# A change to a kernel

A Trainium2 kernel in raw Bass for eight cores. Each change is traced through the code before it is run; then its result is given, and at the end why.

## The inputs

The reference program's inputs, by name, type and shape, before any split over the cores:

~~~text
x: float32 [32, 256, 256]
cond_1024: float32 [32, 256]
L0_cond_router_w: float32 [8, 256]
L0_cond_router_t_w: float32 [8, 256]
L0_cond_router_bias: float32 [8]
L0_cond_sw1: float32 [512, 256]
L0_cond_sw3: float32 [512, 256]
L0_cond_sw2: float32 [256, 512]
L0_cond_rw1: float32 [8, 128, 256]
L0_cond_rw2: float32 [8, 256, 128]
L1_cond_Wx: float32 [256, 256]
L1_cond_Wh: float32 [256, 256]
L1_cond_b: float32 [256]
~~~

## The kernel

This version passes the check below. Parts that the changes do not touch are left out, as marked.

~~~python
from contextlib import ExitStack
import concourse.bass as bass
from concourse import mybir
F32 = mybir.dt.float32
F32R = mybir.dt.float32r
F16 = mybir.dt.float16
ALU = mybir.AluOpType
ACT = mybir.ActivationFunctionType
AX = mybir.AxisListType
P = 128
CORES = 8
BATCH, TIME, DIM = 32, 256, 256
SEQS = BATCH // CORES
EXPERTS = 8
HIDDEN_SHARED = 512
KT = DIM // P
STEPS = 64
CHUNKS = TIME // STEPS
TOK = STEPS * SEQS
SHARED = HIDDEN_SHARED // P
BLOCKS = SHARED + EXPERTS
TILES = 2 * SHARED + EXPERTS
EPS = 1e-9
Z_SCALE = 2.0 ** 8
COND = 0
RW = COND + KT * SEQS
RT = RW + KT * EXPERTS
RB = RT + KT * EXPERTS
RANK = RB + EXPERTS
EYE = RANK + EXPERTS
WH = EYE + P
S_COLS = WH + KT * DIM
TILES_OF = TOK // P
FIRST_TILES, ALL_TILES = TILES_OF, CHUNKS * TILES_OF
LATER_TILES = ALL_TILES - FIRST_TILES
LOGIT_OPS, GATE_OPS, ROUTER_OPS = 1, 23, 24
UP_BANKS = 3
UNITS = ("T0 T1 T2 T3 T4 T5 D0 T6 T7 D1 T8 D2 T9 D3 T10 T11 D4 T12 D5 T13 D6 T14 D7 T15 "
         "D8 D9 D10 D11").split()
UNIT_COLS = KT * P
UNIT_MMS = 6
CHUNK_MMS = len(UNITS) * UNIT_MMS
LOADS = [u.split() for u in ("T0", "T1", "T2 T3", "T4 T5", "T6 T7", "D0 D1", "T8 T9", "D2 D3", "T10 T11", "T12 T13",
                             "T14 T15", "D4 D5", "D6 D7", "D8 D9", "D10 D11")]
PLACES = [u for piece in LOADS for u in piece]
WX = len(PLACES) * UNIT_COLS
W_COLS = WX + KT * DIM
# ... lines 48 to 50 left out
PIECES = list(zip(_ends, _ends[1:])) + [(WX, W_COLS)]
X_AFTER = 4
def place(unit):
    return PLACES.index(unit) * UNIT_COLS
FIRST_SPLITS = [(place(f"T{i}"), place(f"T{i}") + 2 * UNIT_COLS) for i in (2, 4, 6, 8, 10, 12, 14, 0)]
LATER_SPLITS = ([(place(f"D{b}"), place(f"D{b}") + UNIT_COLS) for b in range(BLOCKS)]
                + [(WX + k * DIM, WX + (k + 1) * DIM) for k in range(KT)])
SPLITS = FIRST_SPLITS + LATER_SPLITS
FIRST_X = 2
WHOLE_T = 2
GROUP = 16
GROUPS = STEPS // GROUP
ADD_SLOT = 3
LOW_ROW = 32
BIAS_MMS = KT
INPUT_MMS = BIAS_MMS * 3 * KT
INPUT_LAG = 3
AHEAD, BEHIND = 2, 4
WARM_UPS = 10
def plan():
    blocks = [[], [-2] * AHEAD + [-1] * BEHIND] + [[] for _ in range(2, CHUNKS)]
    inputs = [[] for _ in range(CHUNKS)]
    idle = []
    c = 1
    for t in range(TIME - 1):
        free = RATE + (t < MORE_STEPS)
        for n in range(1, CHUNKS):
            whole, lagged = len(blocks[n]) == CHUNK_MMS, blocks[n] and blocks[n][-1] + INPUT_LAG <= t
            if whole and len(inputs[n]) < (BIAS_MMS + INPUT_MMS if lagged else BIAS_MMS):
                inputs[n] += [t] * INPUT_RATE
                free -= INPUT_RATE
        for _ in range(free):
            if len(blocks[c]) == CHUNK_MMS and c + 1 < CHUNKS:
                c += 1
            (blocks[c] if len(blocks[c]) < CHUNK_MMS else idle).append(t)
    assert all(inputs[n][-1] <= n * STEPS - 3 for n in range(1, CHUNKS))
    return blocks, inputs, idle
RATE, INPUT_RATE = 3, 2
MORE_STEPS = 8
BLOCK_STEPS, INPUT_STEPS, IDLE_STEPS = plan()
# ... lines 91 to 93 left out
    for mm, t in enumerate(BLOCK_STEPS[c]):
# ... lines 95 to 122 left out
PE_WORK, ACT_WORK, DVE_WORK = zip(*([{}] * 3 if c == 0 else work_tables(c) for c in range(CHUNKS)))
# ... lines 124 to 129 left out
    for what, by in wants:
# ... lines 131 to 135 left out
        t += 1
    return act, dve
FIRST_PE = (
    "T0 T1 time_bias logits0 T2 T3 T4 T5 logits1 logits2 logits3 D0 T6 T7 D1 T8 D2 T9 T10 D3 T11 T12 "
    "turn_gates0 turn_gates1 T13 spread0 T14 spread1 T15 spread2 spread3 D4 D5 D6 D7 start D8 D9 D10 D11 inputs"
).split()
FIRST_ACT = (
    "x0 split0 squash0 split1 squash1 squash2 x1 split2 split3 split4 scores split5 squash3 split6 split7 "
    "squash4 squash5 bias squash6 wh squash7 wx squash8 squash9 squash10 squash11"
).split()
FIRST_DVE = (
    "low_x0 low0 half_silu0 low1 product0 cond pick time_bias half_silu1 product1 half_silu2 low_x1 product2 "
    "low2 low3 low4 route0 route1 route2 low5 route3 route4 route5 route6 route7 half_silu3 route8 route9 route10 "
    "product3 route11 route12 route13 low6 route14 route15 route16 route17 route18 route19 route20 route21 "
    "route22 route23 split_gates low7 copy_gates bias wh product4 product5 product6 product7 product8 product9 "
    "product10 product11 residual0 residual1"
).split()
def parted(step):
    what = step.rstrip("0123456789")
    return what, int(step[len(what):] or 0)
ACT_LATER, DVE_LATER = later_tables()
def moe_rnn(nc, x_in, w_in, s_in, b_in, scratch, out):
    with ExitStack() as ctx:
        def sb(name, shape, dt=F32):
            return ctx.enter_context(nc.sbuf_tensor(name, shape, dt))
        def pb(name, shape):
            return ctx.enter_context(nc.psum_tensor(name, shape, F32))
        def sem(name):
            return ctx.enter_context(nc.semaphore(name))
        probe = sb("probe", [P, 1])
        w_raw = sb("w_raw", [P, W_COLS])
        w_hi = sb("w_hi", [P, W_COLS], F32R)
        w_lo = sb("w_lo", [P, W_COLS], F32R)
        small = sb("small", [P, S_COLS])
# ... lines 170 to 172 left out
        x1 = [sb(f"x1_{p}", [P, KT, TOK]) for p in range(2)]
# ... lines 174 to 177 left out
        hs_first = sb("hs_first", [P, BLOCKS, TOK])
# ... lines 179 to 190 left out
        t_bias = sb("t_bias", [P, EXPERTS])
        comb_t = sb("comb_t", [LATER_TILES * EXPERTS, P])
        per_token = {n: sb(n, [P, CHUNKS * TOK // P, EXPERTS])
                     for n in ("logit", "score", "sel", "hit", "first", "mask", "comb")}
        per_tile = {n: sb(n, [P, CHUNKS * TOK // P]) for n in ("top", "den", "inv", "half")}
        gate_twice = sb("gate_twice", [P, TOK // P, LOW_ROW + EXPERTS])
        gate_parts = sb("gate_parts", [LOW_ROW + EXPERTS, TOK], F32R)
        pick = sb("pick", [LOW_ROW + EXPERTS, EXPERTS], F32R)
        rec = [pb(f"rec{p}", [P, 512]) for p in range(2)]
        spare = [pb(f"spare{i}", [P, 512]) for i in range(2)]
        up = [pb(f"up{i}", [P, 512]) for i in range(UP_BANKS)]
        acc = pb("acc", [P, KT, TOK])
        turned, bias_bank = spare[1], rec[0]
        first_gates, later_gates = rec[0], rec[1]
        h = [bank_[:, :].rearrange("p (m n) -> p m n", m=KT) for bank_ in (spare[1], spare[0])]
        spread = [bank_[:, n * TOK:(n + 1) * TOK] for bank_ in (rec[0], *spare, rec[1])
                  for n in range(2)]
        probe_set = sem("probe_set")
        small_loaded = sem("small_loaded")
        wh_loaded = sem("wh_loaded")
        b_loaded = sem("b_loaded")
        x_loaded = [sem(f"x_loaded{c}") for c in range(CHUNKS)]
        w_loaded = [sem(f"w_loaded{i}") for i in range(len(PIECES))]
        comb_stored = sem("comb_stored")
        picks_made = sem("picks_made")
        picks_cleared = sem("picks_cleared")
        gate_twice_cleared = sem("gate_twice_cleared")
# ... lines 218 to 227 left out
        t_bias_done = sem("t_bias_done")
        t_bias_copied = sem("t_bias_copied")
        logits_done = sem("logits_done")
        score_done = sem("score_done")
        router_step = sem("router_step")
        comb_turned = [sem(f"comb_turned{i}") for i in range(2)]
        comb_copied = sem("comb_copied")
        up_done = sem("up_done")
        act_done = sem("act_done")
        u_done = sem("u_done")
        hs_done = sem("hs_done")
        hs_hi_done = sem("hs_hi_done")
        hs_lo_done = sem("hs_lo_done")
        block_done = sem("block_done")
# ... lines 242 to 268 left out
        def high_part(t):
            return state_parts[(t - 1) % 4][:, :, SEQS:2 * SEQS]
        def low_part(t):
            return state_parts[t % 4][:, :, 0:SEQS]
        def up_bank(c, tile):
            return up[(c * TILES + tile) % UP_BANKS][:, 0:TOK]
        def piece_of(col):
            return next(i for i, (a, b) in enumerate(PIECES) if a <= col < b)
        def splits_to(col):
            return next(i for i, (a, b) in enumerate(SPLITS) if a <= col < b) + 1
        def x_parts_to(c, k):
            return c + 1 if c < FIRST_X else FIRST_X + (c - FIRST_X) * KT + k + 1
        @block.sync
        def _(sp):
            def load_x(c):
                sp.dma_start(x[:, c], x_in[c]).then_inc(x_loaded[c], 16)
            load_x(0)
            for n, (a, b) in enumerate(PIECES):
                sp.dma_start(w_raw[:, a:b], w_in[a * P:b * P].rearrange("(p n) -> p n", p=P)).then_inc(w_loaded[n], 16)
                if n + 1 == X_AFTER:
                    for c in range(1, CHUNKS):
                        load_x(c)
            sp.dma_start(small[:, WH:], s_in[:, WH:]).then_inc(wh_loaded, 16)
            sp.wait_ge(b_cleared, 2)
            for row in (0, LOW_ROW):
                sp.dma_start(b_raw[row:row + 1, :], b_in).then_inc(b_loaded, 16)
            def gates_out():
                sp.wait_ge(comb_copied, 1)
                sp.dma_start(scratch[:, :], comb_t[:, :]).then_inc(comb_stored, 16)
                sp.wait_ge(comb_stored, 16)
            def gates_in(c):
                rows = scratch[(c - 1) * 2 * EXPERTS:c * 2 * EXPERTS, :].rearrange("(o r) n -> o (r n)", o=1)
# ... lines 301 to 319 left out
            store(CHUNKS - 1, slice(0, KT), slice(late, TOK))
            sp.wait_ge(out_stored, 16 * (KT * CHUNKS + 1))
        @block.tensor
        def _(pe):
            def mm(dst, w, v, start=False, stop=False):
                return pe.matmul(dst, w, v, start=start, stop=stop, skip_group_check=True)
            def time_bias():
                pe.wait_ge(cond_tiled, 1)
                for k in range(KT):
                    ins = mm(bias_bank[:, 0:EXPERTS], cond_t[:, k, :],
                             small[:, RT + k * EXPERTS:RT + (k + 1) * EXPERTS], k == 0, k == KT - 1)
                ins.then_inc(t_bias_done, 1)
            def logits(c):
                if c == 0:
                    pe.wait_ge(small_loaded, 16)
                pe.wait_ge(x_loaded[c], 16)
                for i in range(TILES_OF):
                    n = c * TILES_OF + i
                    for k in range(KT):
                        ins = mm(turned[:, n * EXPERTS:(n + 1) * EXPERTS], x[:, c, k, i * P:(i + 1) * P],
                                 small[:, RW + k * EXPERTS:RW + (k + 1) * EXPERTS], n == 0 and k == 0)
                ins.then_inc(logits_done, 1)
            def turn_first_gates():
                pe.wait_ge(t_bias_copied, 1)
                pe.wait_ge(router_step, GATE_OPS)
                for n in range(FIRST_TILES):
                    ins = pe.transpose(first_gates[0:LOW_ROW + EXPERTS, n * P:(n + 1) * P], gate_twice[:, n, :],
                                       small[:, EYE:EYE + P])
                ins.then_inc(comb_turned[0], 1)
            def turn_later_gates():
                pe.wait_ge(router_step, ROUTER_OPS)
                pe.transpose(later_gates[0:LATER_TILES * EXPERTS, 0:P],
                             per_token["comb"][:, FIRST_TILES:, :].rearrange("p t e -> p (t e)"),
                             small[:, EYE:EYE + P]).then_inc(comb_turned[1], 1)
            def spread_gates(n):
                if n == 0:
                    pe.wait_ge(picks_made, 2)
                    pe.wait_ge(gate_lo_done, 1)
                if n == 3:
                    pe.wait_ge(comb_copied, 1)
                for e in (2 * n, 2 * n + 1):
                    rows = pick[:, e:e + 1].broadcast_to([LOW_ROW + EXPERTS, P])
                    ins = mm(spread[e], rows, gate_parts[:, :], e % 2 == 0, True)
                ins.then_inc(gate_spread, 1)
            def high_ready(col):
                pe.wait_ge(w_hi_done, splits_to(col))
            def low_ready(col):
                pe.wait_ge(w_lo_done, splits_to(col))
            def up_wait(c, i):
                back, prev = divmod(c * TILES + i - UP_BANKS, TILES)
                if back >= 0:
                    if prev >= 2 * SHARED:
                        pe.wait_ge(act_done, back * BLOCKS + prev - SHARED + 1)
                    elif prev % 2:
                        pe.wait_ge(hs_done, back * BLOCKS + prev // 2 + 1)
                    else:
                        pe.wait_ge(u_done, back * SHARED + prev // 2 + 1)
            def up_whole(i):
                up_wait(0, i)
                col = place(f"T{i}")
                pe.wait_ge(w_loaded[piece_of(col)], 16)
                if i == 0:
                    pe.wait_ge(x_loaded[0], 16)
                for k in range(KT):
                    ins = mm(up_bank(0, i), w_raw[:, col + k * P:col + (k + 1) * P], x[:, 0, k, :], k == 0, k == KT - 1)
                ins.then_inc(up_done, 1)
            def up_mm(c, i, n):
                part, k = divmod(n, KT)
                if n == 0:
                    up_wait(c, i)
                col = place(f"T{i}") + k * P
                if i == (WHOLE_T if c == 0 else 0):
                    if part == 0 and (k == 0 or c >= FIRST_X):
                        pe.wait_ge(x_hi_done, x_parts_to(c, k))
                    if part == 1 and (k == 0 or c >= FIRST_X):
                        pe.wait_ge(x_lo_done, x_parts_to(c, k))
                if (c == 0 or c == 1 and i < WHOLE_T) and k == 0:
                    if part == 0:
                        high_ready(col)
                    if part == 2:
                        low_ready(col)
                w = w_lo if part == 2 else w_hi
                v = x_lo if part == 1 else x_hi
                ins = mm(up_bank(c, i), w[:, col:col + P], v[:, c, k, :], n == 0, n == UNIT_MMS - 1)
                if n == UNIT_MMS - 1:
                    ins.then_inc(up_done, 1)
            def down_whole(b):
                pe.wait_ge(hs_done, b + 1)
                col = place(f"D{b}")
                pe.wait_ge(w_loaded[piece_of(col)], 16)
                for m in range(KT):
                    ins = mm(acc[:, m, :], w_raw[:, col + m * P:col + (m + 1) * P], hs_first[:, b, :],
                             b == 0 and m == 0, b == BLOCKS - 1)
                ins.then_inc(block_done, 1)
            def down_mm(c, b, n):
                part, m = divmod(n, KT)
                col = place(f"D{b}") + m * P
                if n == 0:
                    pe.wait_ge(hs_hi_done, (c - 1) * BLOCKS + b + 1)
                    if b == 0:
                        pe.wait_ge(x1_done, c * KT)
                if c == 1 and part == 0 and m == 0:
                    high_ready(col)
                if c == 1 and part == 1 and m == 0:
                    low_ready(col)
                if part == 2 and m == 0:
                    pe.wait_ge(hs_lo_done, (c - 1) * BLOCKS + b + 1)
                w = w_lo if part == 1 else w_hi
                v = hs_lo[b % 6] if part == 2 else hs_hi[b % 6]
                ins = mm(acc[:, m, :], w[:, col:col + P], v[:, :], b == 0 and n == 0, b == BLOCKS - 1 and part == 2)
                if n == UNIT_MMS - 1:
                    ins.then_inc(block_done, 1)
            def bias_mm(c, m):
                if c == 0 and m == 0:
                    pe.wait_ge(ones_set, 1)
                    pe.wait_ge(b_lo_done, 1)
                    pe.wait_ge(hs_done, SHARED + 2)
                mm(rec[c % 2][:, m * TOK:(m + 1) * TOK], b_parts[:, m * P:(m + 1) * P], ones[:, :], m == 0)
            def input_whole(k):
                if k == 0:
                    pe.wait_ge(wx_scaled, 1)
                pe.wait_ge(x1_done, k + 1)
                for m in range(KT):
                    col = WX + k * DIM + m * P
                    ins = mm(rec[0][:, m * TOK:(m + 1) * TOK], w_raw[:, col:col + P], x1[0][:, k, :])
                if k == KT - 1:
                    ins.then_inc(input_done, 1)
# ... lines 447 to 509 left out
            for what, n in map(parted, FIRST_PE):
                if what == "time_bias":
                    time_bias()
                if what == "logits":
                    logits(n)
                if what == "turn_gates" and n == 0:
                    turn_first_gates()
                if what == "turn_gates" and n == 1:
                    turn_later_gates()
                if what == "spread":
                    spread_gates(n)
                if what == "T" and n < WHOLE_T:
                    up_whole(n)
                elif what == "T":
                    for mm_ in range(UNIT_MMS):
                        up_mm(0, n, mm_)
                if what == "D":
                    down_whole(n)
                if what == "start":
                    for mm_ in range(BIAS_MMS):
                        bias_mm(0, mm_)
# ... lines 531 to 547 left out
        def _(act):
            def split(n):
                a, b = SPLITS[n]
                if a < WX:
                    for i in range(piece_of(a), piece_of(b - 1) + 1):
                        act.wait_ge(w_loaded[i], 16)
                else:
                    act.wait_ge(wx_scaled, 1)
                act.copy(w_hi[:, a:b], w_raw[:, a:b]).then_inc(w_hi_done, 1)
            def scale_wx():
                act.wait_ge(w_loaded[len(PIECES) - 1], 16)
                act.activation(w_raw[:, WX:W_COLS], w_raw[:, WX:W_COLS], ACT.Copy, scale=Z_SCALE
                               ).then_inc(wx_scaled, 1)
            def split_wh():
                act.wait_ge(wh_loaded, 16)
                act.activation(wh_hi[:, :], small[:, WH:WH + KT * DIM], ACT.Copy, scale=Z_SCALE).then_inc(wh_hi_done, 1)
            def split_x(c):
                act.wait_ge(x_loaded[c], 16)
                act.copy(x_hi[:, c], x[:, c]).then_inc(x_hi_done, 1)
            def part_x(n):
                c, k = FIRST_X + n // KT, n % KT
                act.wait_ge(x_loaded[c], 16)
                act.copy(x_hi[:, c, k], x[:, c, k]).then_inc(x_hi_done, 1)
            def split_bias():
                act.wait_ge(b_cleared, 2)
                act.wait_ge(b_loaded, 32)
                act.activation(b_parts[0:LOW_ROW + 1, :], b_raw[:, :], ACT.Copy, scale=Z_SCALE).then_inc(b_hi_done, 1)
            def scores():
                act.wait_ge(router_step, LOGIT_OPS)
                act.activation(per_token["score"][:, :, :], per_token["logit"][:, :, :], ACT.Sigmoid
                               ).then_inc(score_done, 1)
            def squash(c, b):
                tile = 2 * b if b < SHARED else b + SHARED
                act.wait_ge(up_done, c * TILES + tile + 1)
                if c > 0:
                    act.wait_ge(hs_done, (c - 1) * BLOCKS + b + 1)
                if b < SHARED:
                    ins = act.activation(g[b][:, :], up_bank(c, tile), ACT.Tanh, scale=0.5)
                else:
                    ins = act.activation(g[b][:, :], up_bank(c, tile), ACT.Gelu)
                ins.then_inc(act_done, 1)
            def high(c, b):
                act.wait_ge(hs_done, c * BLOCKS + b + 1)
                if (c - 1) * BLOCKS + b >= 6:
                    act.wait_ge(block_done, c * BLOCKS + b - 5)
                act.copy(hs_hi[b % 6][:, :], hs[b % 4][:, :]).then_inc(hs_hi_done, 1)
            def high_x1(c, k):
# ... lines 595 to 623 left out
            for what, n in map(parted, FIRST_ACT):
# ... lines 625 to 632 left out
                if what == "bias":
                    split_bias()
                if what == "scores":
                    scores()
                if what == "squash":
                    squash(0, n)
            act.wait_ge(input_done, 1)
# ... lines 640 to 651 left out
        def _(pool):
            pool.memset(probe[:, :], 0.0).then_inc(probe_set, 1)
            pool.memset(ones[:, :].bitcast(F32), 1.0).then_inc(ones_set, 1)
            pool.memset(b_parts[:, :].bitcast(F32), 0.0).then_inc(b_cleared, 1)
            pool.memset(b_raw[:, :], 0.0).then_inc(b_cleared, 1)
            pool.memset(pick[:, :].bitcast(F32), 0.0).then_inc(picks_cleared, 1)
            pool.memset(gate_twice[:, :, :], 0.0).then_inc(gate_twice_cleared, 1)
            pool.wait_ge(small_loaded, 16)
            pool.tensor_copy(cond_t[:, :, :].rearrange("p k (t b) -> p k t b", b=SEQS),
                             small[:, COND:COND + KT * SEQS].rearrange("p (k o b) -> p k o b", k=KT, o=1)
                             .broadcast_to([P, KT, P // SEQS, SEQS])).then_inc(cond_tiled, 1)
        @block.vector
        def _(dve):
            def low_split(n):
                a, b = SPLITS[n]
                dve.wait_ge(w_hi_done, n + 1)
                dve.tensor_tensor(w_lo[:, a:b], w_raw[:, a:b], w_hi[:, a:b].bitcast(F32), ALU.subtract
                                  ).then_inc(w_lo_done, 1)
# ... lines 670 to 674 left out
            def low_wh():
                dve.wait_ge(wh_hi_done, 1)
                dve.scalar_tensor_tensor(out=wh_lo[:, :], in0=small[:, WH:WH + KT * DIM], scalar=Z_SCALE,
                                         in1=wh_hi[:, :], op0=ALU.mult, op1=ALU.subtract).then_inc(wh_lo_done, 1)
            def low_x(c):
                dve.wait_ge(x_hi_done, c + 1)
                dve.tensor_tensor(x_lo[:, c], x[:, c], x_hi[:, c].bitcast(F32), ALU.subtract).then_inc(x_lo_done, 1)
            def each(v):
                p, n = v.shape
                return v.rearrange("p (t o) -> p t o", o=1).broadcast_to([p, n, EXPERTS])
            def per_expert(v, tiles):
                return v.rearrange("p (o e) -> p o e", o=1).broadcast_to([P, tiles, EXPERTS])
            def routing(op):
                v, first = per_token, slice(0, FIRST_TILES)
                top, den, inv, half = (per_tile[n][:, :] for n in ("top", "den", "inv", "half"))
                bias, rank, t_bias_all = (per_expert(a, ALL_TILES) for a in (
                    small[:, RB:RB + EXPERTS], small[:, RANK:RANK + EXPERTS], t_bias[:, :]))
                logit, score, sel, hit, mask1, mask, comb = (
                    v[n][:, :, :] for n in ("logit", "score", "sel", "hit", "first", "mask", "comb"))
                if op == 0:
                    dve.wait_ge(logits_done, CHUNKS)
                elif op == LOGIT_OPS:
                    dve.wait_ge(score_done, 1)
                else:
                    dve.wait_ge(router_step, op)
                if op == 0:
                    raw = turned[:, 0:ALL_TILES * EXPERTS].rearrange("p (t e) -> p t e", t=ALL_TILES)
                    ins = dve.tensor_tensor(logit, raw, t_bias_all, ALU.add)
                elif op == 1:
                    ins = dve.tensor_tensor(sel, score, bias, ALU.add)
                elif op in (2, 8):
                    ins = dve.tensor_reduce(top, sel, AX.X, ALU.max)
                elif op in (3, 9):
                    ins = dve.tensor_tensor(hit, sel, each(top), ALU.is_equal)
                elif op in (4, 10):
                    ins = dve.tensor_tensor(hit, hit, rank, ALU.mult)
                elif op in (5, 11):
                    ins = dve.tensor_reduce(top, hit, AX.X, ALU.max)
                elif op in (6, 12):
                    ins = dve.tensor_tensor(mask1 if op == 6 else mask, hit, each(top), ALU.is_equal)
                elif op == 7:
                    ins = dve.scalar_tensor_tensor(out=sel, in0=mask1, scalar=-3.0e38, in1=sel, op0=ALU.mult,
                                                   op1=ALU.add)
                elif op == 13:
                    ins = dve.tensor_tensor(mask, mask1, mask, ALU.add)
                elif op == 14:
                    ins = dve.tensor_tensor(comb, mask, score, ALU.mult)
                elif op == 15:
                    ins = dve.tensor_reduce(den, comb, AX.X, ALU.add)
                elif op == 16:
                    ins = dve.tensor_scalar(inv, den, EPS, None, ALU.add)
                elif op == 17:
                    ins = dve.tensor_scalar(half, den, EPS, 0.5, ALU.is_le, ALU.mult)
                elif op == 18:
                    ins = dve.reciprocal(inv, inv)
                elif op == 19:
                    ins = dve.tensor_tensor(mask, mask, each(half), ALU.mult)
                elif op == 20:
                    ins = dve.tensor_tensor(comb, comb, each(inv), ALU.mult)
                elif op in (21, 22):
                    if op == 21:
                        dve.wait_ge(gate_twice_cleared, 1)
                    col = 0 if op == 21 else LOW_ROW
                    ins = dve.tensor_tensor(gate_twice[:, :, col:col + EXPERTS], v["comb"][:, first, :],
                                            v["mask"][:, first, :], ALU.max)
                else:
                    later = slice(FIRST_TILES, ALL_TILES)
                    ins = dve.tensor_tensor(v["comb"][:, later, :], v["comb"][:, later, :], v["mask"][:, later, :], ALU.max)
                ins.then_inc(router_step, 1)
            def split_gates():
                dve.wait_ge(comb_turned[0], 1)
                dve.tensor_copy(gate_parts[:, :], first_gates[0:LOW_ROW + EXPERTS, 0:TOK]).then_inc(gate_hi_done, 1)
                dve.wait_ge(gate_hi_done, 1)
                low = slice(LOW_ROW, LOW_ROW + EXPERTS)
                dve.tensor_tensor(gate_parts[low, :], first_gates[low, 0:TOK], gate_parts[low, :].bitcast(F32),
                                  ALU.subtract).then_inc(gate_lo_done, 1)
            def copy_gates():
                dve.wait_ge(comb_turned[1], 1)
                dve.tensor_copy(comb_t[:, :], later_gates[0:LATER_TILES * EXPERTS, 0:P]).then_inc(comb_copied, 1)
            def make_picks():
                dve.wait_ge(small_loaded, 16)
# ... lines 756 to 778 left out
            def product(c, b):
# ... lines 780 to 787 left out
                else:
# ... lines 789 to 791 left out
                    elif e == 0:
                        dve.wait_ge(gate_loaded[c], 16)
                    dve.wait_ge(act_done, c * BLOCKS + b + 1)
                    halves = [v.rearrange("p (s n) -> p s n", s=2) for v in (into, g[b][:, :])]
                    gates = spread[e].rearrange("p (s n) -> p s n", s=2) if c == 0 else gate_bc[c % 2][:, :, e, :]
                    dve.tensor_tensor(halves[0], halves[1], gates, ALU.mult).then_inc(hs_done, 1)
            def low(c, b):
                dve.wait_ge(hs_hi_done, (c - 1) * BLOCKS + b + 1)
                if (c - 1) * BLOCKS + b >= 6:
                    dve.wait_ge(block_done, c * BLOCKS + b - 5)
                dve.tensor_tensor(hs_lo[b % 6][:, :], hs[b % 4][:, :], hs_hi[b % 6][:, :].bitcast(F32), ALU.subtract
                                  ).then_inc(hs_lo_done, 1)
            def residual(c, m):
                if m == 0:
                    dve.wait_ge(block_done, (c + 1) * BLOCKS)
                    if c >= 2:
                        dve.wait_ge(out_stored, 16 * KT * (c - 1))
                dve.scalar_tensor_tensor(out=x1[c % 2][:, m, :], in0=acc[:, m, :], scalar=1.0 / 3.0, in1=x[:, c, m, :],
                                         op0=ALU.mult, op1=ALU.add).then_inc(x1_done, 1)
            def low_x1(c, k):
                dve.wait_ge(x1_hi_done, (c - 1) * KT + k + 1)
                if c > 1:
                    dve.wait_ge(input_done, c)
                dve.tensor_tensor(x1_lo[:, k, :], x1[c % 2][:, k, :], x1_hi[:, k, :].bitcast(F32), ALU.subtract
                                  ).then_inc(x1_lo_done, 1)
# ... lines 817 to 842 left out
            for what, n in map(parted, FIRST_DVE):
# ... lines 844 to 854 left out
                    low_x(n)
                if what == "low":
                    low_split(n)
                if what == "route":
                    routing(n)
                if what == "split_gates":
                    split_gates()
                if what == "copy_gates":
# ... lines 863 to 879 left out
def kernel(x, cond_1024, L0_cond_router_w, L0_cond_router_t_w, L0_cond_router_bias, L0_cond_sw1,
# ... lines 881 to 884 left out
    def rows(a):
        a = np.asarray(a).reshape(KT, P, -1)
        return a.transpose(1, 0, 2).reshape(P, -1)
    def cols(a):
        return rows(np.asarray(a).T)
    x_np = np.asarray(x).reshape(CORES, SEQS, CHUNKS, STEPS, KT, P).transpose(0, 2, 5, 4, 3, 1)
    x_np = np.ascontiguousarray(x_np).reshape(CORES, CHUNKS, P, KT, TOK)
    w1, w3, wx = cols(L0_cond_sw1), cols(L0_cond_sw3), rows(L1_cond_Wx)
    sw2, rw1, rw2 = np.asarray(L0_cond_sw2), np.asarray(L0_cond_rw1), np.asarray(L0_cond_rw2)
    def unit(name):
        i = int(name[1:])
        if name[0] == "T" and i < 2 * SHARED:
            return (w3 if i % 2 else w1).reshape(P, KT, SHARED, P)[:, :, i // 2].reshape(P, UNIT_COLS)
        if name[0] == "T":
            return rw1[i - 2 * SHARED].reshape(P, KT, P).transpose(2, 1, 0).reshape(P, UNIT_COLS)
        if i < SHARED:
            return sw2[:, i * P:(i + 1) * P].T
        return rw2[i - SHARED].T
    w_np = np.concatenate([np.concatenate([unit(name) for name in piece], axis=1).reshape(-1) for piece in LOADS]
                          + [wx.reshape(-1)])
    bias = np.broadcast_to(np.asarray(L0_cond_router_bias)[None, :], (P, EXPERTS))
    rank = np.broadcast_to(np.arange(EXPERTS, 0, -1, dtype=np.float32)[None, :], (P, EXPERTS))
    eye = np.eye(P, dtype=np.float32)
    b_np = np.asarray(L1_cond_b).reshape(1, DIM)
    maps = []
    for n in range(CORES):
        cond = np.asarray(cond_1024)[n * SEQS:(n + 1) * SEQS]
        s_np = np.concatenate([cols(cond), cols(L0_cond_router_w), cols(L0_cond_router_t_w), bias, rank, eye,
                               rows(L1_cond_Wh)], axis=1)
        maps.append({"x_in": x_np[n], "w_in": w_np, "s_in": np.ascontiguousarray(s_np), "b_in": b_np})
    nc = bacc.Bacc("TRN2", target_bir_lowering=False, num_devices=CORES)
    ins = [nc.dram_tensor(n, a.shape, F32, kind="ExternalInput").ap() for n, a in maps[0].items()]
    scratch = nc.dram_tensor("scratch", (LATER_TILES * EXPERTS, P), F32, kind="Internal").ap()
    out = nc.dram_tensor("out", (P, CHUNKS, KT, TOK), F32, kind="ExternalOutput").ap()
# ... lines 919 to 924 left out
~~~

## The check

Each version is built for the chip and then run in the instruction-level simulator with its race detector on. The run must end, and the outputs must be finite and agree with the reference within bounds. A version can fail by a data race, a semaphore race, a deadlock, NaN or inf, wrong values, a read of memory that it has not written, or a refusal by the build. The simulator fills memory that was never written with NaN and refuses most reads of bytes that still belong to an earlier tile.

## Change 1, to the kernel above

~~~diff
--- before.py
+++ after.py
@@ -31,9 +31,10 @@
 WH = EYE + P
 S_COLS = WH + KT * DIM
 TILES_OF = TOK // P
-FIRST_TILES, ALL_TILES = TILES_OF, CHUNKS * TILES_OF
-LATER_TILES = ALL_TILES - FIRST_TILES
-LOGIT_OPS, GATE_OPS, ROUTER_OPS = 1, 23, 24
+ALL_TILES = CHUNKS * TILES_OF
+ROUTE_TILES = [(0, TILES_OF), (TILES_OF, ALL_TILES)]
+LATER_TILES = ALL_TILES - TILES_OF
+LOGIT_OPS, ROUTER_OPS = 1, [22, 21]
 UP_BANKS = 3
 UNITS = ("T0 T1 T2 T3 T4 T5 D0 T6 T7 D1 T8 D2 T9 D3 T10 T11 D4 T12 D5 T13 D6 T14 D7 T15 "
          "D8 D9 D10 D11").split()
@@ -52,12 +53,12 @@
 X_AFTER = 4
 def place(unit):
     return PLACES.index(unit) * UNIT_COLS
-FIRST_SPLITS = [(place(f"T{i}"), place(f"T{i}") + 2 * UNIT_COLS) for i in (2, 4, 6, 8, 10, 12, 14, 0)]
+FIRST_SPLITS = [(place(f"T{i}"), place(f"T{i}") + 2 * UNIT_COLS) for i in (4, 6, 8, 10, 12, 14, 0, 2)]
 LATER_SPLITS = ([(place(f"D{b}"), place(f"D{b}") + UNIT_COLS) for b in range(BLOCKS)]
                 + [(WX + k * DIM, WX + (k + 1) * DIM) for k in range(KT)])
 SPLITS = FIRST_SPLITS + LATER_SPLITS
 FIRST_X = 2
-WHOLE_T = 2
+WHOLE_T = 4
 GROUP = 16
 GROUPS = STEPS // GROUP
 ADD_SLOT = 3
@@ -66,7 +67,7 @@
 INPUT_MMS = BIAS_MMS * 3 * KT
 INPUT_LAG = 3
 AHEAD, BEHIND = 2, 4
-WARM_UPS = 10
+WARM_UPS = 8
 def plan():
     blocks = [[], [-2] * AHEAD + [-1] * BEHIND] + [[] for _ in range(2, CHUNKS)]
     inputs = [[] for _ in range(CHUNKS)]
@@ -136,19 +137,23 @@
         t += 1
     return act, dve
 FIRST_PE = (
-    "T0 T1 time_bias logits0 T2 T3 T4 T5 logits1 logits2 logits3 D0 T6 T7 D1 T8 D2 T9 T10 D3 T11 T12 "
-    "turn_gates0 turn_gates1 T13 spread0 T14 spread1 T15 spread2 spread3 D4 D5 D6 D7 start D8 D9 D10 D11 inputs"
+    "T0 T1 time_bias logits0 T2 T3 T4 logits1 T5 D0 logits2 D1 T6 logits3 T7 T8 D2 turn_gates0 T9 T10 spread0 "
+    "spread1 spread2 D3 T11 T12 spread3 T13 T14 T15 left4 left5 left6 left7 start left8 left9 left10 left11 "
+    "turn_gates1 right4 right5 right6 right7 right8 right9 right10 right11 inputs"
 ).split()
 FIRST_ACT = (
-    "x0 split0 squash0 split1 squash1 squash2 x1 split2 split3 split4 scores split5 squash3 split6 split7 "
-    "squash4 squash5 bias squash6 wh squash7 wx squash8 squash9 squash10 squash11"
+    "x0 squash0 scores0 split0 squash1 x1 squash2 split1 split2 squash3 split3 scores1 split4 squash4 split5 "
+    "squash5 split6 split7 squash6 bias squash7 wh squash8 wx squash9 squash10 squash11"
 ).split()
 FIRST_DVE = (
-    "low_x0 low0 half_silu0 low1 product0 cond pick time_bias half_silu1 product1 half_silu2 low_x1 product2 "
-    "low2 low3 low4 route0 route1 route2 low5 route3 route4 route5 route6 route7 half_silu3 route8 route9 route10 "
-    "product3 route11 route12 route13 low6 route14 route15 route16 route17 route18 route19 route20 route21 "
-    "route22 route23 split_gates low7 copy_gates bias wh product4 product5 product6 product7 product8 product9 "
-    "product10 product11 residual0 residual1"
+    "cond pick low_x0 half_silu0 product0 time_bias first_route0 first_route1 first_route2 first_route3 low0 "
+    "first_route4 first_route5 half_silu1 first_route6 first_route7 product1 first_route8 first_route9 low_x1 "
+    "half_silu2 first_route10 first_route11 product2 first_route12 first_route13 first_route14 first_route15 low1 "
+    "first_route16 first_route17 first_route18 first_route19 first_route20 first_route21 low2 half_silu3 low3 later_route0 product3 low4 "
+    "later_route1 later_route2 later_route3 split_gates low5 later_route4 later_route5 later_route6 product4 "
+    "product5 low6 product6 later_route7 later_route8 product7 low7 later_route9 later_route10 product8 bias "
+    "later_route11 later_route12 product9 wh later_route13 later_route14 product10 later_route15 later_route16 "
+    "product11 later_route17 later_route18 later_route19 later_route20 copy_gates residual0 residual1"
 ).split()
 def parted(step):
     what = step.rstrip("0123456789")
@@ -192,7 +197,7 @@
         comb_t = sb("comb_t", [LATER_TILES * EXPERTS, P])
         per_token = {n: sb(n, [P, CHUNKS * TOK // P, EXPERTS])
                      for n in ("logit", "score", "sel", "hit", "first", "mask", "comb")}
-        per_tile = {n: sb(n, [P, CHUNKS * TOK // P]) for n in ("top", "den", "inv", "half")}
+        per_tile = {n: sb(n, [P, CHUNKS * TOK // P]) for n in ("top", "den")}
         gate_twice = sb("gate_twice", [P, TOK // P, LOW_ROW + EXPERTS])
         gate_parts = sb("gate_parts", [LOW_ROW + EXPERTS, TOK], F32R)
         pick = sb("pick", [LOW_ROW + EXPERTS, EXPERTS], F32R)
@@ -201,9 +206,10 @@
         up = [pb(f"up{i}", [P, 512]) for i in range(UP_BANKS)]
         acc = pb("acc", [P, KT, TOK])
         turned, bias_bank = spare[1], rec[0]
-        first_gates, later_gates = rec[0], rec[1]
+        first_gates, later_gates = rec[0], spare[0]
+        first_sums = [acc[:, 0, :], rec[1][:, 0:TOK]]
         h = [bank_[:, :].rearrange("p (m n) -> p m n", m=KT) for bank_ in (spare[1], spare[0])]
-        spread = [bank_[:, n * TOK:(n + 1) * TOK] for bank_ in (rec[0], *spare, rec[1])
+        spread = [bank_[:, n * TOK:(n + 1) * TOK] for bank_ in (rec[0], *spare, rec[0])
                   for n in range(2)]
         probe_set = sem("probe_set")
         small_loaded = sem("small_loaded")
@@ -229,7 +235,8 @@
         t_bias_copied = sem("t_bias_copied")
         logits_done = sem("logits_done")
         score_done = sem("score_done")
-        router_step = sem("router_step")
+        router_step = [sem(f"router_step{i}") for i in range(2)]
+        left_done = sem("left_done")
         comb_turned = [sem(f"comb_turned{i}") for i in range(2)]
         comb_copied = sem("comb_copied")
         up_done = sem("up_done")
@@ -281,10 +288,15 @@
         @block.sync
         def _(sp):
             def load_x(c):
-                sp.dma_start(x[:, c], x_in[c]).then_inc(x_loaded[c], 16)
-            load_x(0)
-            for n, (a, b) in enumerate(PIECES):
+                sp.dma_start(x[:, c], x_in[c].rearrange("(p k n) -> p k n", k=KT, n=TOK)).then_inc(x_loaded[c], 16)
+            def load_w(n):
+                a, b = PIECES[n]
                 sp.dma_start(w_raw[:, a:b], w_in[a * P:b * P].rearrange("(p n) -> p n", p=P)).then_inc(w_loaded[n], 16)
+            for k in range(KT):
+                sp.dma_start(x[:, 0, k], x_in[0].rearrange("(k p n) -> k p n", k=KT, n=TOK)[k]).then_inc(x_loaded[0], 16)
+                load_w(k)
+            for n in range(KT, len(PIECES)):
+                load_w(n)
                 if n + 1 == X_AFTER:
                     for c in range(1, CHUNKS):
                         load_x(c)
@@ -332,31 +344,35 @@
             def logits(c):
                 if c == 0:
                     pe.wait_ge(small_loaded, 16)
-                pe.wait_ge(x_loaded[c], 16)
+                if c > 0:
+                    pe.wait_ge(x_loaded[c], 16)
                 for i in range(TILES_OF):
                     n = c * TILES_OF + i
                     for k in range(KT):
                         ins = mm(turned[:, n * EXPERTS:(n + 1) * EXPERTS], x[:, c, k, i * P:(i + 1) * P],
                                  small[:, RW + k * EXPERTS:RW + (k + 1) * EXPERTS], n == 0 and k == 0)
                 ins.then_inc(logits_done, 1)
-            def turn_first_gates():
-                pe.wait_ge(t_bias_copied, 1)
-                pe.wait_ge(router_step, GATE_OPS)
-                for n in range(FIRST_TILES):
-                    ins = pe.transpose(first_gates[0:LOW_ROW + EXPERTS, n * P:(n + 1) * P], gate_twice[:, n, :],
+            def turn_gates(i):
+                pe.wait_ge(router_step[i], ROUTER_OPS[i])
+                if i == 0:
+                    pe.wait_ge(t_bias_copied, 1)
+                    for n in range(TILES_OF):
+                        ins = pe.transpose(first_gates[0:LOW_ROW + EXPERTS, n * P:(n + 1) * P], gate_twice[:, n, :],
+                                           small[:, EYE:EYE + P])
+                else:
+                    pe.wait_ge(hs_done, SHARED + 4)
+                    ins = pe.transpose(later_gates[0:LATER_TILES * EXPERTS, 0:P],
+                                       per_token["comb"][:, TILES_OF:, :].rearrange("p t e -> p (t e)"),
                                        small[:, EYE:EYE + P])
-                ins.then_inc(comb_turned[0], 1)
-            def turn_later_gates():
-                pe.wait_ge(router_step, ROUTER_OPS)
-                pe.transpose(later_gates[0:LATER_TILES * EXPERTS, 0:P],
-                             per_token["comb"][:, FIRST_TILES:, :].rearrange("p t e -> p (t e)"),
-                             small[:, EYE:EYE + P]).then_inc(comb_turned[1], 1)
+                ins.then_inc(comb_turned[i], 1)
             def spread_gates(n):
                 if n == 0:
                     pe.wait_ge(picks_made, 2)
                     pe.wait_ge(gate_lo_done, 1)
+                if n == 2:
+                    pe.wait_ge(router_step[1], LOGIT_OPS)
                 if n == 3:
-                    pe.wait_ge(comb_copied, 1)
+                    pe.wait_ge(hs_done, SHARED + 2)
                 for e in (2 * n, 2 * n + 1):
                     rows = pick[:, e:e + 1].broadcast_to([LOW_ROW + EXPERTS, P])
                     ins = mm(spread[e], rows, gate_parts[:, :], e % 2 == 0, True)
@@ -378,9 +394,9 @@
                 up_wait(0, i)
                 col = place(f"T{i}")
                 pe.wait_ge(w_loaded[piece_of(col)], 16)
-                if i == 0:
-                    pe.wait_ge(x_loaded[0], 16)
                 for k in range(KT):
+                    if i == 0:
+                        pe.wait_ge(x_loaded[0], 16 * (k + 1))
                     ins = mm(up_bank(0, i), w_raw[:, col + k * P:col + (k + 1) * P], x[:, 0, k, :], k == 0, k == KT - 1)
                 ins.then_inc(up_done, 1)
             def up_mm(c, i, n):
@@ -403,14 +419,17 @@
                 ins = mm(up_bank(c, i), w[:, col:col + P], v[:, c, k, :], n == 0, n == UNIT_MMS - 1)
                 if n == UNIT_MMS - 1:
                     ins.then_inc(up_done, 1)
-            def down_whole(b):
+            def down_whole(b, halves):
                 pe.wait_ge(hs_done, b + 1)
                 col = place(f"D{b}")
                 pe.wait_ge(w_loaded[piece_of(col)], 16)
-                for m in range(KT):
-                    ins = mm(acc[:, m, :], w_raw[:, col + m * P:col + (m + 1) * P], hs_first[:, b, :],
-                             b == 0 and m == 0, b == BLOCKS - 1)
-                ins.then_inc(block_done, 1)
+                for m in halves:
+                    ins = mm(first_sums[m], w_raw[:, col + m * P:col + (m + 1) * P], hs_first[:, b, :],
+                             b == 0, b == BLOCKS - 1)
+                    if m == 0 and b == BLOCKS - 1:
+                        ins.then_inc(left_done, 1)
+                    if m == KT - 1:
+                        ins.then_inc(block_done, 1)
             def down_mm(c, b, n):
                 part, m = divmod(n, KT)
                 col = place(f"D{b}") + m * P
@@ -433,7 +452,7 @@
                 if c == 0 and m == 0:
                     pe.wait_ge(ones_set, 1)
                     pe.wait_ge(b_lo_done, 1)
-                    pe.wait_ge(hs_done, SHARED + 2)
+                    pe.wait_ge(hs_done, BLOCKS)
                 mm(rec[c % 2][:, m * TOK:(m + 1) * TOK], b_parts[:, m * P:(m + 1) * P], ones[:, :], m == 0)
             def input_whole(k):
                 if k == 0:
@@ -512,10 +531,8 @@
                     time_bias()
                 if what == "logits":
                     logits(n)
-                if what == "turn_gates" and n == 0:
-                    turn_first_gates()
-                if what == "turn_gates" and n == 1:
-                    turn_later_gates()
+                if what == "turn_gates":
+                    turn_gates(n)
                 if what == "spread":
                     spread_gates(n)
                 if what == "T" and n < WHOLE_T:
@@ -524,7 +541,11 @@
                     for mm_ in range(UNIT_MMS):
                         up_mm(0, n, mm_)
                 if what == "D":
-                    down_whole(n)
+                    down_whole(n, range(KT))
+                if what == "left":
+                    down_whole(n, [0])
+                if what == "right":
+                    down_whole(n, [1])
                 if what == "start":
                     for mm_ in range(BIAS_MMS):
                         bias_mm(0, mm_)
@@ -562,7 +583,7 @@
                 act.wait_ge(wh_loaded, 16)
                 act.activation(wh_hi[:, :], small[:, WH:WH + KT * DIM], ACT.Copy, scale=Z_SCALE).then_inc(wh_hi_done, 1)
             def split_x(c):
-                act.wait_ge(x_loaded[c], 16)
+                act.wait_ge(x_loaded[c], 16 * KT if c == 0 else 16)
                 act.copy(x_hi[:, c], x[:, c]).then_inc(x_hi_done, 1)
             def part_x(n):
                 c, k = FIRST_X + n // KT, n % KT
@@ -572,9 +593,10 @@
                 act.wait_ge(b_cleared, 2)
                 act.wait_ge(b_loaded, 32)
                 act.activation(b_parts[0:LOW_ROW + 1, :], b_raw[:, :], ACT.Copy, scale=Z_SCALE).then_inc(b_hi_done, 1)
-            def scores():
-                act.wait_ge(router_step, LOGIT_OPS)
-                act.activation(per_token["score"][:, :, :], per_token["logit"][:, :, :], ACT.Sigmoid
+            def scores(i):
+                a, b = ROUTE_TILES[i]
+                act.wait_ge(router_step[i], LOGIT_OPS)
+                act.activation(per_token["score"][:, a:b, :], per_token["logit"][:, a:b, :], ACT.Sigmoid
                                ).then_inc(score_done, 1)
             def squash(c, b):
                 tile = 2 * b if b < SHARED else b + SHARED
@@ -633,7 +655,7 @@
                 if what == "bias":
                     split_bias()
                 if what == "scores":
-                    scores()
+                    scores(n)
                 if what == "squash":
                     squash(0, n)
             act.wait_ge(input_done, 1)
@@ -684,21 +706,22 @@
                 return v.rearrange("p (t o) -> p t o", o=1).broadcast_to([p, n, EXPERTS])
             def per_expert(v, tiles):
                 return v.rearrange("p (o e) -> p o e", o=1).broadcast_to([P, tiles, EXPERTS])
-            def routing(op):
-                v, first = per_token, slice(0, FIRST_TILES)
-                top, den, inv, half = (per_tile[n][:, :] for n in ("top", "den", "inv", "half"))
-                bias, rank, t_bias_all = (per_expert(a, ALL_TILES) for a in (
+            def routing(i, op):
+                a, b = ROUTE_TILES[i]
+                n, done = b - a, router_step[i]
+                logit, score, sel, hit, mask1, mask, comb = (
+                    per_token[k][:, a:b, :] for k in ("logit", "score", "sel", "hit", "first", "mask", "comb"))
+                top, den = (per_tile[k][:, a:b] for k in ("top", "den"))
+                bias, rank, t_bias_all = (per_expert(v, n) for v in (
                     small[:, RB:RB + EXPERTS], small[:, RANK:RANK + EXPERTS], t_bias[:, :]))
-                logit, score, sel, hit, mask1, mask, comb = (
-                    v[n][:, :, :] for n in ("logit", "score", "sel", "hit", "first", "mask", "comb"))
                 if op == 0:
-                    dve.wait_ge(logits_done, CHUNKS)
+                    dve.wait_ge(logits_done, (1, CHUNKS)[i])
                 elif op == LOGIT_OPS:
-                    dve.wait_ge(score_done, 1)
+                    dve.wait_ge(score_done, i + 1)
                 else:
-                    dve.wait_ge(router_step, op)
+                    dve.wait_ge(done, op)
                 if op == 0:
-                    raw = turned[:, 0:ALL_TILES * EXPERTS].rearrange("p (t e) -> p t e", t=ALL_TILES)
+                    raw = turned[:, a * EXPERTS:b * EXPERTS].rearrange("p (t e) -> p t e", t=n)
                     ins = dve.tensor_tensor(logit, raw, t_bias_all, ALU.add)
                 elif op == 1:
                     ins = dve.tensor_tensor(sel, score, bias, ALU.add)
@@ -722,25 +745,23 @@
                 elif op == 15:
                     ins = dve.tensor_reduce(den, comb, AX.X, ALU.add)
                 elif op == 16:
-                    ins = dve.tensor_scalar(inv, den, EPS, None, ALU.add)
+                    ins = dve.scalar_tensor_tensor(out=mask, in0=each(den), scalar=EPS, in1=mask, op0=ALU.is_le,
+                                                   op1=ALU.mult)
                 elif op == 17:
-                    ins = dve.tensor_scalar(half, den, EPS, 0.5, ALU.is_le, ALU.mult)
+                    ins = dve.tensor_scalar(den, den, EPS, None, ALU.add)
                 elif op == 18:
-                    ins = dve.reciprocal(inv, inv)
+                    ins = dve.reciprocal(den, den)
                 elif op == 19:
-                    ins = dve.tensor_tensor(mask, mask, each(half), ALU.mult)
-                elif op == 20:
-                    ins = dve.tensor_tensor(comb, comb, each(inv), ALU.mult)
-                elif op in (21, 22):
-                    if op == 21:
-                        dve.wait_ge(gate_twice_cleared, 1)
-                    col = 0 if op == 21 else LOW_ROW
-                    ins = dve.tensor_tensor(gate_twice[:, :, col:col + EXPERTS], v["comb"][:, first, :],
-                                            v["mask"][:, first, :], ALU.max)
+                    ins = dve.tensor_tensor(comb, comb, each(den), ALU.mult)
                 else:
-                    later = slice(FIRST_TILES, ALL_TILES)
-                    ins = dve.tensor_tensor(v["comb"][:, later, :], v["comb"][:, later, :], v["mask"][:, later, :], ALU.max)
-                ins.then_inc(router_step, 1)
+                    out = comb
+                    if i == 0:
+                        if op == 20:
+                            dve.wait_ge(gate_twice_cleared, 1)
+                        col = 0 if op == 20 else LOW_ROW
+                        out = gate_twice[:, :, col:col + EXPERTS]
+                    ins = dve.scalar_tensor_tensor(out=out, in0=mask, scalar=0.5, in1=comb, op0=ALU.mult, op1=ALU.max)
+                ins.then_inc(done, 1)
             def split_gates():
                 dve.wait_ge(comb_turned[0], 1)
                 dve.tensor_copy(gate_parts[:, :], first_gates[0:LOW_ROW + EXPERTS, 0:TOK]).then_inc(gate_hi_done, 1)
@@ -802,11 +823,14 @@
                 dve.tensor_tensor(hs_lo[b % 6][:, :], hs[b % 4][:, :], hs_hi[b % 6][:, :].bitcast(F32), ALU.subtract
                                   ).then_inc(hs_lo_done, 1)
             def residual(c, m):
-                if m == 0:
+                if c == 0 and m == 0:
+                    dve.wait_ge(left_done, 1)
+                elif c == 0 or m == 0:
                     dve.wait_ge(block_done, (c + 1) * BLOCKS)
                     if c >= 2:
                         dve.wait_ge(out_stored, 16 * KT * (c - 1))
-                dve.scalar_tensor_tensor(out=x1[c % 2][:, m, :], in0=acc[:, m, :], scalar=1.0 / 3.0, in1=x[:, c, m, :],
+                dve.scalar_tensor_tensor(out=x1[c % 2][:, m, :], in0=first_sums[m] if c == 0 else acc[:, m, :],
+                                         scalar=1.0 / 3.0, in1=x[:, c, m, :],
                                          op0=ALU.mult, op1=ALU.add).then_inc(x1_done, 1)
             def low_x1(c, k):
                 dve.wait_ge(x1_hi_done, (c - 1) * KT + k + 1)
@@ -855,8 +879,8 @@
                     low_x(n)
                 if what == "low":
                     low_split(n)
-                if what == "route":
-                    routing(n)
+                if what in ("first_route", "later_route"):
+                    routing(0 if what == "first_route" else 1, n)
                 if what == "split_gates":
                     split_gates()
                 if what == "copy_gates":
@@ -888,7 +912,9 @@
     def cols(a):
         return rows(np.asarray(a).T)
     x_np = np.asarray(x).reshape(CORES, SEQS, CHUNKS, STEPS, KT, P).transpose(0, 2, 5, 4, 3, 1)
-    x_np = np.ascontiguousarray(x_np).reshape(CORES, CHUNKS, P, KT, TOK)
+    x_np = x_np.reshape(CORES, CHUNKS, P, KT, TOK)
+    x_np = np.stack([(x_np[:, c].transpose(0, 2, 1, 3) if c == 0 else x_np[:, c]).reshape(CORES, -1)
+                     for c in range(CHUNKS)], axis=1)
     w1, w3, wx = cols(L0_cond_sw1), cols(L0_cond_sw3), rows(L1_cond_Wx)
     sw2, rw1, rw2 = np.asarray(L0_cond_sw2), np.asarray(L0_cond_rw1), np.asarray(L0_cond_rw2)
     def unit(name):
@@ -911,7 +937,7 @@
         cond = np.asarray(cond_1024)[n * SEQS:(n + 1) * SEQS]
         s_np = np.concatenate([cols(cond), cols(L0_cond_router_w), cols(L0_cond_router_t_w), bias, rank, eye,
                                rows(L1_cond_Wh)], axis=1)
-        maps.append({"x_in": x_np[n], "w_in": w_np, "s_in": np.ascontiguousarray(s_np), "b_in": b_np})
+        maps.append({"x_in": np.ascontiguousarray(x_np[n]), "w_in": w_np, "s_in": np.ascontiguousarray(s_np), "b_in": b_np})
     nc = bacc.Bacc("TRN2", target_bir_lowering=False, num_devices=CORES)
     ins = [nc.dram_tensor(n, a.shape, F32, kind="ExternalInput").ap() for n, a in maps[0].items()]
     scratch = nc.dram_tensor("scratch", (LATER_TILES * EXPERTS, P), F32, kind="Internal").ap()
~~~

### Trace

1. Hunks in order.
- Constants: `ROUTE_TILES`, `ROUTER_OPS = 1, [22, 21]`; `FIRST_TILES` and `GATE_OPS` go.
- `FIRST_SPLITS` order becomes T4, T6, ..., T14, T0, T2; `WHOLE_T` 4; `WARM_UPS` 8.
- The three FIRST lists are reordered; routing is split into first and later, and D4..D11 into left and right.
- `per_tile` loses inv and half.
- PSUM: `later_gates` moves to spare[0], `first_sums` is acc half 0 and rec[1], spread 6 and 7 move to rec[0].
- Semaphores: two `router_step`, new `left_done`.
- SP: chunk 0 of x arrives in two DMAs, both on `x_loaded[0]`.
- PE: logits, turn_gates, spread, up_whole and bias_mm change their waits, down_whole its targets and increments.
- ACT: split_x(0) waits 32; scores per range.
- DVE: routing and residual.
- Host: x_in is flat per chunk, with chunk 0 k-major.

2. Sizes: TOK = 64*4 = 256, KT = 2, TILES_OF = 2, ALL_TILES = 8. rec, spare and up are one bank each; acc is 2*256 fp32, one bank. SBUF shrinks by two small tiles.

3. Splits. `splits_to` gives T4 1, T6 2, ..., T14 6, T0 7, T2 8. T0..T3 run whole; T4 is first to read `x_hi`, and `i == (WHOLE_T if c == 0 else 0)` gives it the x waits. In chunk 1, `c == 1 and i < WHOLE_T` makes T0..T3 wait 7 and 8. The T4 range spans the piece "T4 T5". Closed.

4. Could the early PE/DVE order deadlock? T3 wants u_done 1; half_silu0 follows x0 and squash0, which need T0 only. T4 wants hs_done 1 and low0. Before low0 stand time_bias and first_route0..3: logits0 precedes T2, and scores0 waits only for first_route0. T6 wants low1, after product2, which needs T4 and T5. T8 wants low2, after first_route21; that chain needs no T8. T9 wants half_silu3 (T6). T10 wants product3, behind later_route0, whose `logits_done` 4 follows logits3, issued before T7. No cycle.

5. Does first_route0 read bank spare[1] while logits1 writes it? It waits `logits_done` 1 only. PE issues T4 before logits1, and T4's part 2 waits `w_lo_done` 1. low0 stands after first_route3 on DVE, and first_route1 waits for score_done, which needs first_route0's increment. The read is over before logits1. spread2 overwrites this bank after `pe.wait_ge(router_step[1], LOGIT_OPS)`, so after later_route0. Closed by those two waits.

6. Bank rec[0]: time bias, first gates, spread0, spread3, bias. turn_gates(0) waits `t_bias_copied`; spread0 waits `gate_lo_done`; spread3 waits hs_done SHARED + 2 = 6, so products 4 and 5 have read spread 0 and 1; bias_mm(0) waits hs_done 12, after products 10 and 11. Can hs_done 12 arrive while PE stands at `start`? T15 and spread3 were issued earlier; bias and wh on DVE need ACT's copies after squash6 and squash7. It can. product's own gate wait is left out (product).

7. Bank spare[0]: spread1 is read by products 6 and 7, and turn_gates(1) waits hs_done 8. later_route20 makes `router_step[1]` 21. DVE's copy_gates follows it and needs PE only to pass left11, for which all products are done. residual0 then takes `left_done`. No cycle. Later h writes there follow `input_whole`'s x1_done waits, behind copy_gates on the strict FIFO DVE queue; state code is left out.

8. Sums. The Trainium skill's PSUM page says a starting matmul clears the bits of its whole bank over the quadrants written. D0 now starts twice, in acc and in rec[1], different banks, with other groups in neither. left 4..11 and right 4..11 accumulate. `block_done` rises on m = 1 only: 4 + 8 = 12, matching residual(0,1)'s wait. residual(0,0) reads acc while right writes rec[1]: different banks. Chunk 1's down_mm at b = 0 waits x1_done 2 before restarting acc; bias_mm(1) into rec[1] is planned after chunk 1's whole block, hence after that wait. Closed.

9. Routing. Each op waits `done` for its predecessor. Op 16 reads den and scales mask; op 17 then rewrites den, waiting 17. Op 20 gives max(mask*0.5, comb), the old value. First has ops 0..21 = 22, later 0..20 = 21: equal to `ROUTER_OPS`. Shapes are [P,2,8] and [P,6,8]; `each(den)` broadcasts accordingly. The local `out` shadows only inside routing. `score_done` 1 and 2 come from ACT in order. Values hold.

10. Host layout. Chunk 0 is transposed to [KT, P, TOK] and read by "(k p n) -> k p n"; the others keep p, k, n. Each x_in row is 128*2*256 elements. Matching.

11. Now `x_loaded[0]`. SP issues, with no wait between:
`sp.dma_start(x[:, 0, k], ...).then_inc(x_loaded[0], 16)` for k = 0, load_w(0), then k = 1 on the same semaphore, load_w(1). PE in up_whole(0):
`pe.wait_ge(x_loaded[0], 16 * (k + 1))`.
Trip k = 0 waits 16 and reads x[:, 0, 0, :]; trip k = 1 waits 32 and reads x[:, 0, 1, :]. At 32 the total is complete, so the second read, split_x(0) at `16 * KT`, and logits(0), which sits behind T0 on PE, are sound.

12. Is 16 reached only by the first DMA? Both DMAs may be in flight, since SP never waits. The skill's DMA page says a DMA runs on up to 16 engines, each posting +1, that completion is not FIFO per issuing engine, and that with two DMAs sharing one semaphore a wait for 16·(k+1) can pass early because the later DMA's increments fill the count. Its advice is one semaphore per slot in flight. So the value 16 may hold, say, 10 from k = 0 and 6 from k = 1, and T0's first matmul may read part of x[:, 0, 0] unlanded.

13. Does a printed line order them? Between the two x DMAs stands only load_w(0), on w_loaded[0]; PE waits that piece before the loop, but it proves nothing about the first x DMA, since same-queue data is unordered. No wait separates the second x DMA from the first's completion. The old `if i == 0` wait had one DMA behind it. The other loads printed use one semaphore each, or wait for the full total as `b_loaded, 32` does. The suspicion stands.

14. Weighing. Banks, counts, orders and values close. The one fault is the partial wait of 16 on `x_loaded[0]`, which increments of either DMA can meet. It is met at the very first real matmul, T0. It is certain in the code's structure, though simulated values may come out right if the first DMA lands first; the detector's treatment of same-queue DMAs is the remaining doubt. Being a wait that different increments can satisfy, it should show as a semaphore race rather than a plain data race. The forecast is failure by a semaphore race.

Verdict before the run: it fails with a semaphore race (chance of passing: 20 in 100).

### Result

The version failed with a data race.

~~~text
RaceCondition: Single-core race (core 0)
READ(t_bias) without proper synchronization with prior op WRITE(t_bias) which is DVE instruction #7, but this READ is only synchronized with DVE instructions through #5.
Prior Instruction I-5005 : DVE TensorCopy wait:S[t_bias_done]>=1 out=[dt.float32@t_bias_set:[[8, 128], [1, 8]]] in=[dt.float32@rec0_set:[[512, 128], [1, 8]]]  update:S[t_bias_copied]++1
Current Instruction I-5007 : DVE TensorTensor wait:S[logits_done]>=1 out=[dt.float32@logit_set:[[64, 128], [1, 16]]] in=[dt.float32@spare1_set:[[512, 128], [1, 16]], dt.float32@t_bias_set:[[8, 128], [0, 2], [1, 8]]] op=AluOpType.add  update:S[router_step0]++1
~~~

## Trying a fix

The message says that DVE instruction #7, the `time_bias` copy from `rec0` that raises `t_bias_copied`, writes `t_bias`, while the next add into `logit` reads it synchronized only through #5. That add is op 0 of `first_route0`. It waits `logits_done` 1, which PE raises without waiting for the copy, so only DVE queue order stands between write and read. The change set this off by placing `first_route0` directly after `time_bias` in `FIRST_DVE` and reducing the wait to one chunk. Formerly other DVE steps with cross-engine waits stood between them. A repair can make op 0 wait for the copy's own completion, `t_bias_copied` 1. Placing it in op 0 covers both ranges and keeps the new order. The other printed routing ops wait for their predecessors.

~~~diff
--- before.py
+++ after.py
@@ -716,4 +716,5 @@
                     small[:, RB:RB + EXPERTS], small[:, RANK:RANK + EXPERTS], t_bias[:, :]))
                 if op == 0:
+                    dve.wait_ge(t_bias_copied, 1)
                     dve.wait_ge(logits_done, (1, CHUNKS)[i])
                 elif op == LOGIT_OPS:
~~~

The added wait orders the read of `t_bias` after the copy that wrote it. The copy stands earlier on DVE and needs only `t_bias_done`, so no cycle arises, and the message shows one increment meeting the count of 1. The remaining risks are a second fault behind this one: the shared `x_loaded[0]` count, or the reuse of spare[0] after `copy_gates`. T0 passed its partial wait before the reported read, which makes a pass more likely than not. Chance of passing: 70 in 100.

The patched version passed the check.

The run confirms that waiting for `t_bias_copied` clears the reported race and that none of the risks named in the forecast fails this check; it was not run on a chip. The patch cures the fault and keeps the new order. For `later_route0` the wait is redundant, since the same queue has already passed it. The unmended place is the partial wait on `x_loaded[0]`, which the pass does not prove sound.

## Why change 1 failed

The Trainium skill's VectorE page decides it: issue order and DRAIN do not make a same-engine read-after-write safe, so a chip could read stale `t_bias`. Before the change `logits_done` 4 protected the read: `logits1` to `logits3` followed T5, and `up_wait(0, 5)` requires `u_done` 2, which likely comes from `half_silu1` (left out), queued after `time_bias`.

The trace in hindsight. Step 9 went wrong: "Each op waits `done` for its predecessor." Only the `else` branch does. Op 0 waits `logits_done` and op 1 waits `score_done`, so op 0's operand `t_bias_all` was never given a writer. Step 5 tested the same `logits_done` wait for spare[1] alone, and step 6 met `t_bias_copied` only at `turn_gates(0)`.

Step 14's "The one fault" is therefore false, and so is its claim that the orders close. Its forecast of a semaphore race was wrong too. The patched version keeps the partial wait on `x_loaded[0]` and passes, so this check does not report it.

Taken alone, that wait does not show that the first half has landed, for the reason step 12 gives. The second DMA's increments are ordered neither after the wait for 16 nor after all the increments that it counts: the DMAs spread over several engines, and nothing orders one engine's increments against another's.

Step 13 goes too far, however, with "it proves nothing about the first x DMA". Unlike a data write, a DMA's completion increment is a strongly ordered write: it lands only after every earlier write from its engine. `load_w(0)` is issued after the first x DMA, and both have 128 partitions on each side, so both run on all 16 engines. PE's wait for `w_loaded[0]` at 16, which stands before the loop, therefore covers the first half, and step 12's unlanded read does not follow here. The protection rests on that weight load and its wait, not on the count of 16; one semaphore for each half would make it explicit and keep the early start of T0.

To carry over. When a change lowers the count a wait asks for, or moves its producer earlier, list every operand of the waiting instruction and find the wait that covers its writer, including a writer just ahead on the same Vector queue.
